# Thinning of semaphore waits and reordering of Scalar-engine stages in the layer-0 edge pipeline and the layer-1 aggregation pipeline

A Trainium2 kernel in raw Bass, reviewed for correctness before it was run.

## The reference

~~~python
import numpy as np
import jax
import jax.numpy as jnp
def _softmax(x, axis=-1):
    return jax.nn.softmax(x, axis=axis)
def _gelu(x):
    return jax.nn.gelu(x, approximate=True)
def _silu(x):
    return jax.nn.silu(x)
def _sigmoid(x):
    return jax.nn.sigmoid(x)
def _layernorm(x, axis=-1, eps=1e-05):
    m = jnp.mean(x, axis=axis, keepdims=True)
    v = jnp.var(x, axis=axis, keepdims=True)
    return (x - m) / jnp.sqrt(v + eps)
def _scatter_add(tgt, idx, src, axis=0):
    return tgt.at[idx].add(src)
def _segment_sum(src, seg, n):
    return jax.ops.segment_sum(src, seg, n)
kernel_name = 'mk_gnn_preln_d2_gnn_r32_42a811'
def setup_inputs(seed: int=0):
    np.random.seed(seed)
    _w = jnp.asarray
    def _rec_inputs():
        import jax
        import jax.numpy as jnp
        _gk = jax.random.key(seed)
        x = -0.0006008 + 1.001 * jax.random.normal(jax.random.fold_in(_gk, 1), (3125, 256), jnp.float32)
        src = jax.random.randint(jax.random.fold_in(_gk, 2), (50000,), 0, 3125, jnp.int32)
        dst = jnp.minimum((3125 * jax.random.uniform(jax.random.fold_in(_gk, 3), (50000,)) ** 2.0).astype(jnp.int32), 99999)
        _o = jnp.argsort(dst, stable=True)
        src = src[_o]
        dst = dst[_o]
        edge_attr_64 = 0.000312547 + 1.00004 * jax.random.normal(jax.random.fold_in(_gk, 11), (50000, 64), jnp.float32)
        edge_type_64 = jax.random.randint(jax.random.fold_in(_gk, 13), (50000,), 0, 64, jnp.int32)
        return (x, src, dst, edge_attr_64, edge_type_64)
    x, src, dst, edge_attr_64, edge_type_64 = _rec_inputs()
    def _L0_gnn_setup():
        import jax, jax.numpy as jnp
        import numpy as np
        N, E, H, DE = (10000, 250000, 256, 64)
        EPS = 1e-05
        def _lin_init(k, fan_in, shape):
            s = 1.0 / np.sqrt(fan_in)
            return jax.random.uniform(k, shape, jnp.float32, -s, s)
        key = jax.random.key(seed)
        ks = jax.random.split(key, 12)
        x = jax.random.normal(ks[0], (N, H), jnp.float32)
        edge_index = jax.random.randint(ks[1], (2, E), 0, N)
        edge_attr = jax.random.normal(ks[2], (E, DE), jnp.float32)
        d_in = H + DE
        W1 = _lin_init(ks[3], d_in, (d_in, H))
        b1 = _lin_init(ks[4], d_in, (H,))
        W2 = _lin_init(ks[5], H, (H, H))
        b2 = _lin_init(ks[6], H, (H,))
        Wg = _lin_init(ks[7], d_in, (d_in, H))
        bg = _lin_init(ks[8], d_in, (H,))
        gamma = jnp.ones((H,), jnp.float32)
        beta = jnp.zeros((H,), jnp.float32)
        return {'x': x, 'edge_index': edge_index, 'edge_attr': edge_attr, 'W1': W1, 'b1': b1, 'W2': W2, 'b2': b2, 'Wg': Wg, 'bg': bg, 'gamma': gamma, 'beta': beta}
    _L0_gnn_all = _L0_gnn_setup()
    _L0_gnn_in = {k: v for k, v in _L0_gnn_all.items() if k in ('W1', 'b1', 'W2', 'b2', 'Wg', 'bg', 'gamma', 'beta')}
    del _L0_gnn_all
    def _L1_gnn_setup():
        import jax, jax.numpy as jnp
        import numpy as np
        N_NODES = 50000
        N_EDGES = 15625
        IN_DIM = 256
        HID = 64
        HEADS = 4
        N_REL = 64
        key = jax.random.key(seed)
        ks = jax.random.split(key, 16)
        s = 0.02
        return {'node_features': jax.random.normal(ks[0], (N_NODES, IN_DIM), jnp.float32), 'edge_index': jax.random.randint(ks[1], (2, N_EDGES), 0, N_NODES, jnp.int32), 'edge_relations': jax.random.randint(ks[2], (N_EDGES,), 0, N_REL, jnp.int32), 'query_emb': jax.random.normal(ks[3], (IN_DIM,), jnp.float32), 'Wq': jax.random.normal(ks[4], (IN_DIM, HID * HEADS), jnp.float32) * s, 'bq': jnp.zeros((HID * HEADS,), jnp.float32), 'Wk': jax.random.normal(ks[5], (IN_DIM, HID * HEADS), jnp.float32) * s, 'bk': jnp.zeros((HID * HEADS,), jnp.float32), 'Wv': jax.random.normal(ks[6], (IN_DIM, HID * HEADS), jnp.float32) * s, 'bv': jnp.zeros((HID * HEADS,), jnp.float32), 'rel_w': jax.random.normal(ks[7], (N_REL, HID), jnp.float32) * s, 'Wo': jax.random.normal(ks[8], (HID * HEADS, IN_DIM), jnp.float32) * s, 'bo': jnp.zeros((IN_DIM,), jnp.float32), 'gamma': jnp.ones((IN_DIM,), jnp.float32), 'beta': jnp.zeros((IN_DIM,), jnp.float32)}
    _L1_gnn_all = _L1_gnn_setup()
    _L1_gnn_in = {k: v for k, v in _L1_gnn_all.items() if k in ('query_emb', 'Wq', 'bq', 'Wk', 'bk', 'Wv', 'bv', 'rel_w', 'Wo', 'bo', 'gamma', 'beta')}
    del _L1_gnn_all
    return {'x': x, 'src': src, 'dst': dst, 'edge_attr_64': edge_attr_64, 'edge_type_64': edge_type_64, 'L0_gnn_W1': _L0_gnn_in['W1'], 'L0_gnn_b1': _L0_gnn_in['b1'], 'L0_gnn_W2': _L0_gnn_in['W2'], 'L0_gnn_b2': _L0_gnn_in['b2'], 'L0_gnn_Wg': _L0_gnn_in['Wg'], 'L0_gnn_bg': _L0_gnn_in['bg'], 'L0_gnn_gamma': _L0_gnn_in['gamma'], 'L0_gnn_beta': _L0_gnn_in['beta'], 'L1_gnn_query_emb': _L1_gnn_in['query_emb'], 'L1_gnn_Wq': _L1_gnn_in['Wq'], 'L1_gnn_bq': _L1_gnn_in['bq'], 'L1_gnn_Wk': _L1_gnn_in['Wk'], 'L1_gnn_bk': _L1_gnn_in['bk'], 'L1_gnn_Wv': _L1_gnn_in['Wv'], 'L1_gnn_bv': _L1_gnn_in['bv'], 'L1_gnn_rel_w': _L1_gnn_in['rel_w'], 'L1_gnn_Wo': _L1_gnn_in['Wo'], 'L1_gnn_bo': _L1_gnn_in['bo'], 'L1_gnn_gamma': _L1_gnn_in['gamma'], 'L1_gnn_beta': _L1_gnn_in['beta']}
def reference(x, src, dst, edge_attr_64, edge_type_64, L0_gnn_W1, L0_gnn_b1, L0_gnn_W2, L0_gnn_b2, L0_gnn_Wg, L0_gnn_bg, L0_gnn_gamma, L0_gnn_beta, L1_gnn_query_emb, L1_gnn_Wq, L1_gnn_bq, L1_gnn_Wk, L1_gnn_bk, L1_gnn_Wv, L1_gnn_bv, L1_gnn_rel_w, L1_gnn_Wo, L1_gnn_bo, L1_gnn_gamma, L1_gnn_beta):
    import jax
    import jax.numpy as jnp
    def _L0_gnn_ref(x, edge_index, edge_attr, W1, b1, W2, b2, Wg, bg, gamma, beta):
        import jax, jax.numpy as jnp
        import numpy as np
        N, E, H, DE = (10000, 250000, 256, 64)
        EPS = 1e-05
        def _lin_init(k, fan_in, shape):
            s = 1.0 / np.sqrt(fan_in)
            return jax.random.uniform(k, shape, jnp.float32, -s, s)
        src, dst = (edge_index[0], edge_index[1])
        ei = jnp.concatenate([x[src], edge_attr], axis=-1)
        core = jnp.maximum(ei @ W1 + b1, 0.0) @ W2 + b2
        gate = jax.nn.sigmoid(ei @ Wg + bg)
        msg = gate * core
        agg = jax.ops.segment_sum(msg, dst, num_segments=x.shape[0])
        out = agg + x
        mu = jnp.mean(out, axis=-1, keepdims=True)
        var = jnp.var(out, axis=-1, keepdims=True)
        out = (out - mu) * jax.lax.rsqrt(var + EPS) * gamma + beta
        return out
    def _L1_gnn_ref(node_features, edge_index, edge_relations, query_emb, Wq, bq, Wk, bk, Wv, bv, rel_w, Wo, bo, gamma, beta):
        import jax, jax.numpy as jnp
        import numpy as np
        N_NODES = 50000
        N_EDGES = 15625
        IN_DIM = 256
        HID = 64
        HEADS = 4
        N_REL = 64
        N = node_features.shape[0]
        D = rel_w.shape[1]
        H = Wq.shape[1] // D
        enh = node_features + 0.1 * query_emb[None, :]
        Q = (enh @ Wq + bq).reshape(N, H, D)
        K = (enh @ Wk + bk).reshape(N, H, D)
        V = (enh @ Wv + bv).reshape(N, H, D)
        src, dst = (edge_index[0], edge_index[1])
        rel = rel_w[edge_relations]
        mod_k = K[src] + 0.2 * rel[:, None, :]
        scores = jnp.einsum('ehd,ehd->eh', Q[dst], mod_k) / D ** 0.5
        seg_max = jax.ops.segment_max(scores, dst, num_segments=N)
        ex = jnp.exp(scores - seg_max[dst])
        denom = jax.ops.segment_sum(ex, dst, num_segments=N)
        w = ex / denom[dst]
        agg = jax.ops.segment_sum(w[:, :, None] * V[src], dst, num_segments=N)
        deg = jax.ops.segment_sum(jnp.ones((src.shape[0],), jnp.float32), dst, num_segments=N)
        msgs = jnp.where(deg[:, None, None] > 0, agg, V)
        out = msgs.reshape(N, H * D) @ Wo + bo
        x = out + node_features
        mu = jnp.mean(x, axis=-1, keepdims=True)
        var = jnp.var(x, axis=-1, keepdims=True)
        return (x - mu) / jnp.sqrt(var + 1e-05) * gamma + beta
    edge_index = jnp.stack([src, dst])
    h = jnp.maximum(_layernorm(x, axis=-1), 0.0)
    x = x + _L0_gnn_ref(h, edge_index, edge_attr_64, L0_gnn_W1, L0_gnn_b1, L0_gnn_W2, L0_gnn_b2, L0_gnn_Wg, L0_gnn_bg, L0_gnn_gamma, L0_gnn_beta)
    h = jnp.maximum(_layernorm(x, axis=-1), 0.0)
    x = x + _L1_gnn_ref(h, edge_index, edge_type_64, L1_gnn_query_emb, L1_gnn_Wq, L1_gnn_bq, L1_gnn_Wk, L1_gnn_bk, L1_gnn_Wv, L1_gnn_bv, L1_gnn_rel_w, L1_gnn_Wo, L1_gnn_bo, L1_gnn_gamma, L1_gnn_beta)
    return x
_drawn_inputs = setup_inputs
def setup_inputs(seed=0):
    import zlib
    import numpy as np
    out = dict(_drawn_inputs(seed))
    spreads = {'L0_gnn_gamma': (1.0, 0.2),
     'L0_gnn_beta': (0.0, 0.1),
     'L1_gnn_bq': (0.0, 0.8),
     'L1_gnn_bk': (0.0, 0.8),
     'L1_gnn_bv': (0.0, 0.429),
     'L1_gnn_bo': (0.0, 0.1),
     'L1_gnn_gamma': (1.0, 0.2),
     'L1_gnn_beta': (0.0, 0.1)}
    factors = {'L0_gnn_bg': 7.728,
     'L1_gnn_query_emb': 8.0,
     'L1_gnn_Wq': 8.0,
     'L1_gnn_Wk': 8.0,
     'L1_gnn_rel_w': 8.0}
    for name, (base, spread) in spreads.items():
        noise = np.random.default_rng([zlib.crc32(name.encode()), seed]).standard_normal(out[name].shape)
        drawn = base * np.exp(spread * noise) if base else spread * noise
        out[name] = jnp.asarray(drawn.astype(out[name].dtype))
    for name, factor in factors.items():
        out[name] = (out[name] * factor).astype(out[name].dtype)
    return out
~~~

## The kernel before

This version passed the check below.

Parts that the change does not touch are left out, as marked.

~~~python
import concourse.bass as bass
from concourse import mybir
from contextlib import ExitStack
NODES, EDGES, HID, EDGE_DIM, RELS, HEADS = 3125, 50000, 256, 64, 64, 4
P = 128
HEAD = HID // HEADS
CHUNK = 256
CHUNKS = -(-EDGES // CHUNK)
WINDOWS = -(-NODES // P)
WPAD = WINDOWS + WINDOWS % 2
BLOCKS = CHUNKS + WINDOWS - 1
HALF_C = CHUNKS // 2
HALF_B = BLOCKS // 2
NO_NODE = 4096
FAR = 8192.0
BIG = 1e30
EPS = 1e-5
SLOTS = 4
RING = 5
SHARES = 32
AGGW = HID + HEADS
assert CHUNKS % 2 == 0 and BLOCKS % SLOTS == 0 and BLOCKS % (2 * RING) == 0
def build(nc, x, src, dst, etype, ea, w1, wg, b_cat, w2, b2, ln0, query_col, wqkv, b_qkv, rel, wo, b_o, ln1, out):
    f32, i32, f32r, bf16 = mybir.dt.float32, mybir.dt.int32, mybir.dt.float32r, mybir.dt.bfloat16
    ALU, ACT, AX = mybir.AluOpType, mybir.ActivationFunctionType, mybir.AxisListType
    ds = bass.ds
    edge_in_tab = nc.dram_tensor("edge_in_tab", (WPAD * P, 2 * HID), f32, kind="Internal").ap()
    kv_tab = nc.dram_tensor("kv_tab", (WPAD * P, 2 * HID), f32, kind="Internal").ap()
    block_values = nc.dram_tensor("block_values", (BLOCKS // 2, P, 2, 2 * HID), f32, kind="Internal").ap()
    row_tab = nc.dram_tensor("row_tab", (BLOCKS, 2 * CHUNK), bf16, kind="Internal").ap()
    ctx = ExitStack()
    with ctx:
        def sem(name):
            return ctx.enter_context(nc.semaphore(name))
        def sems(name, n):
            return [sem(f"{name}{i}") for i in range(n)]
        def sb(where, name, shape, dt):
            return where.enter_context(nc.sbuf_tensor(name, shape, dt))
# ... lines 39 to 107 left out
        with l1:
            agg = sb(l1, "agg", [P, WINDOWS, AGGW], f32)
            exp_col = sb(l1, "exp_col", [P, BLOCKS, 2, HEADS], f32)
            rel_parts = sb(l1, "rel_parts", [P, HID], f32r)
            rel_sb = sb(l1, "rel_sb", [P, HEAD], f32)
# ... lines 113 to 148 left out
            with a3:
                values = sb(a3, "values", [P, RING, 2, 2 * HID], f32)
                weighted = sb(a3, "weighted", [P, RING, 2, AGGW], f32)
                dist1 = sb(a3, "dist1", [P, RING, 2, P], f32)
                hot1 = sb(a3, "hot1", [P, RING, 2, P], f32)
                v_in = sb(a3, "v_in", [P, 2, HID], f32)
                empty = sb(a3, "empty", [P, WINDOWS, HEADS], f32)
# ... lines 156 to 164 left out
        bank = [ctx.enter_context(nc.psum_tensor(f"bank{i}", [P, 512], f32)) for i in range(8)]
        nat_in, x_in, w_in, lw_in, row_out = sem("nat_in"), sem("x_in"), sem("w_in"), sem("lw_in"), sem("row_out")
        pool_step, consts, act_consts = sem("pool_step"), sem("consts"), sem("act_consts")
        d_step, a_step = sem("d_step"), sem("a_step")
        counted, cumulated, sel_ready, rows_ready, off_ready, cols_ready, meta_ready = (
            sem(n) for n in ("counted", "cumulated", "sel_ready", "rows_ready", "off_ready", "cols_ready", "meta_ready"))
        w_hi_done, w_lo_done, wqkv_hi_done, wqkv_lo_done, bo_hi_done, bo_lo_done = (
            sem(n) for n in ("w_hi_done", "w_lo_done", "wqkv_hi_done", "wqkv_lo_done", "bo_hi_done", "bo_lo_done"))
        var_done, std_done, norm_done = sem("var_done"), sem("std_done"), sem("norm_done")
        h_done, ht_ready, ht_hi_done, ht_lo_done, proj_ready, row_ready = (
            sem(n) for n in ("h_done", "ht_ready", "ht_hi_done", "ht_lo_done", "proj_ready", "row_ready"))
        row_stored = sems("row_stored", 2)
        gath_in, ea_arrived = sems("gath_in", SLOTS), sems("ea_arrived", SLOTS)
        idx_done, ea_hi_done, ea_lo_done, z_ready, relu_hi_done, relu_lo_done, gate_done, core_ready = (
            sem(n) for n in ("idx_done", "ea_hi_done", "ea_lo_done", "z_ready", "relu_hi_done", "relu_lo_done",
                             "gate_done", "core_ready"))
        gate_ready, gate_added, msg_done, msg_hi_done, msg_lo_done, dist_done, hot_done, sum_ready, sum_added = (
            sem(n) for n in ("gate_ready", "gate_added", "msg_done", "msg_hi_done", "msg_lo_done", "dist_done", "hot_done",
                             "sum_ready", "sum_added"))
        beta_added, beta1_added, n1_done, scaled_done, x1_done = (
            sem(n) for n in ("beta_added", "beta1_added", "n1_done", "scaled_done", "x1_done"))
        h2_done, ht2_ready, ht2_hi_done, ht2_lo_done, qkv_ready, qkv_done, q_hi_done, q_lo_done = (
            sem(n) for n in ("h2_done", "ht2_ready", "ht2_hi_done", "ht2_lo_done", "qkv_ready", "qkv_done",
                             "q_hi_done", "q_lo_done"))
        kv_stored = sems("kv_stored", 2)
        brow_in, gath1_in = sems("brow_in", SLOTS), sems("gath1_in", SLOTS)
        idx1_done, spread_ready, hot_t_done, key_ready, key_copied, query_ready, prod_done, score_done = (
            sem(n) for n in ("idx1_done", "spread_ready", "hot_t_done", "key_ready", "key_copied", "query_ready",
                             "prod_done", "score_done"))
        srow_ready, local_done, lends_ready, carried, carry_ready, max_done, exp_done, expt_ready, weights_done = (
            sem(n) for n in ("srow_ready", "local_done", "lends_ready", "carried", "carry_ready", "max_done",
                             "exp_done", "expt_ready", "weights_done"))
        values_saved, values_in = sems("values_saved", SLOTS), sems("values_in", RING)
        weighted_done, wsum_done, dist1_done, hot1_done, agg_ready, agg_added = (
            sem(n) for n in ("weighted_done", "wsum_done", "dist1_done", "hot1_done", "agg_ready", "agg_added"))
        v_arrived, y_stored = sems("v_arrived", 2), sems("y_stored", 2)
        ow_in, inv_done, mean_done, mix_done, mt_ready, mt_hi_done, mt_lo_done, o_ready, o_done = (
            sem(n) for n in ("ow_in", "inv_done", "mean_done", "mix_done", "mt_ready", "mt_hi_done", "mt_lo_done",
                             "o_ready", "o_done"))
        x2_normed, x2_scaled, y_done = sem("x2_normed"), sem("x2_scaled"), sem("y_done")
        idx_seen, rel_in, rel_done, agg_zero = sem("idx_seen"), sem("rel_in"), sem("rel_done"), sem("agg_zero")
        def after(engine, signal, n):
            if not isinstance(n, int) or n > 0:
                engine.wait_ge(signal, n)
        def pipeline(engine, stages, count, body, straight=False):
            rounds = count // body
            def step(k, u):
                for stage, lag in stages:
                    if isinstance(k, int) and not 0 <= body * k + u - lag < count:
                        continue
                    stage(k + (u - lag) // body, (u - lag) % body)
            peeled = -(-max(lag for _, lag in stages) // body) + 1
            for k in range(peeled):
                for u in range(body):
                    step(k, u)
            if straight:
# ... lines 221 to 234 left out
        def _(sp):
# ... lines 236 to 255 left out
            def store_rows(k, q):
                sp.wait_ge(row_ready, 2 * k + q + 1)
                sp.dma_start(edge_in_tab[ds((2 * k + q) * P, P), :], node_row[:, q, :]).then_inc(row_stored[q], 16)
            pipeline(sp, [(store_rows, 0)], WPAD, 2)
            def load_edges(k, q):
                b = SLOTS * k + q
                after(sp, ea_lo_done, b - SLOTS + 1)
                c = sp.value_load(chunk_i[0:1, ds(b, 1)], min_val=0, max_val=CHUNKS - 1)
                chunk = ea[ds(c, 1), :, :].rearrange("o d e -> (o d) e")
                for half in range(2):
                    sp.dma_start(ea_in[half * EDGE_DIM:(half + 1) * EDGE_DIM, q, :], chunk).then_inc(ea_arrived[q], 16)
            pipeline(sp, [(load_edges, 0)], BLOCKS, SLOTS)
            sp.wait_ge(sum_added, BLOCKS)
            sp.dma_start(wqkv_sb, wqkv.rearrange("(c p) n -> p c n", p=P)).then_inc(rel_in, 16)
            sp.dma_start(b_qkv_sb[:], b_qkv.to_broadcast([P, 3 * HID])).then_inc(rel_in, 16)
# ... lines 271 to 273 left out
            def store_keys_values(k, q):
                w = 2 * k + q
                sp.wait_ge(qkv_done, w + 1)
                sp.dma_start(kv_tab[ds(w * P, P), :], qkv_row[:, q, 0:2 * HID]).then_inc(kv_stored[q], 16)
            pipeline(sp, [(store_keys_values, 0)], WPAD, 2)
            node_phase_over(sp)
            sp.wait_ge(q_lo_done, WPAD)
            sp.wait_ge(row_out, 32)
            sp.wait_ge(consts, 2)
            def load_block_row(k, q):
                b = SLOTS * k + q
                after(sp, spread_ready, b - SLOTS + 1)
                sp.dma_start(block_row[0:1, q, :, :].rearrange("p k e -> p (k e)"), row_tab[ds(b, 1), :]).then_inc(brow_in[q], 16)
            def save_values(k, q):
                b = SLOTS * k + q
                sp.wait_ge(gath1_in[q], 32 * (k + 1))
                sp.dma_start(block_values[ds(2 * k + q // 2, 1), :, q % 2, :].rearrange("o p (i f) -> (o p) i f", i=2), gath[:, q, :, HID:]).then_inc(values_saved[q], 16)
            pipeline(sp, [(load_block_row, 0), (save_values, 3)], BLOCKS, SLOTS)
            for q in range(SLOTS):
                sp.wait_ge(values_saved[q], 16 * (BLOCKS // SLOTS))
            sp.wait_ge(weights_done, 4)
            def load_values(k, slot):
                pair = RING * k + slot
                after(sp, weighted_done, 2 * (pair - RING + 1))
                sp.dma_start(values[:, slot, :, :], block_values[ds(pair, 1), :, :, :].rearrange("o p j f -> (o p) j f")).then_inc(values_in[slot], 16)
            pipeline(sp, [(load_values, 0)], BLOCKS // 2, RING)
            sp.dma_start(b_o_sb[:], b_o.to_broadcast([2 * SHARES, HID])).then_inc(ow_in, 16)
            for i in range(2):
# ... lines 302 to 313 left out
        def _(pool):
# ... lines 315 to 332 left out
            def gather_blocks(table, arrived, idx_signal, freed, saved=None):
                def one(first, u, half, turn=0):
                    b, q = first + u, u % SLOTS
                    if q == 0:
                        g.tensor_copy(idx[:, half, :, :], src_col[:, ds(b, SLOTS), :]).then_inc(idx_signal, 1)
                    after(pool, freed, b - SLOTS + 1)
                    if saved and not (isinstance(b, int) and b < SLOTS):
# ... lines 340 to 352 left out
            for q in range(2):
                pool.wait_ge(row_stored[q], 16 * (WPAD // 2))
            gather_blocks(edge_in_tab, gath_in, idx_done, gate_added)
            pool.wait_ge(lw_in, 3 * 16)
            g.tensor_tensor(xs[:], xs[:], ln0_sb[:, 1:2, :].to_broadcast([P, WPAD, HID]), ALU.add).then_inc(beta_added, 1)
# ... lines 358 to 376 left out
        def _(act):
            s = nc.scalar
            act.wait_ge(consts, 1)
            s.copy(ident_r[:], ident[:]).then_inc(act_consts, 1)
            s.mul(share[:], ones_c[0:2 * SHARES, 0:P], 1 / SHARES).then_inc(act_consts, 1)
            act.wait_ge(w_in, 9 * 16)
            s.copy(w_node_hi[:], w_node[:]).then_inc(w_hi_done, 1)
            s.copy(w_edge_hi[:], w_edge[:]).then_inc(w_hi_done, 1)
            s.copy(w2_hi[:], w2_sb[:]).then_inc(w_hi_done, 1)
            s.copy(b2_parts[:], b2_sb[:]).then_inc(w_hi_done, 1)
            def normed(done):
                def stage(k, q):
                    w = 2 * k + q
                    s.activation(hs[:, ds(w, 1), :].rearrange("p o f -> p (o f)"),
                                 xs[:, ds(w, 1), :].rearrange("p o f -> p (o f)"), ACT.Relu,
                                 bias=shift[:, ds(w, 1)], scale=rstd[:, ds(w, 1)]).then_inc(done, 1)
                return stage
            def high_rows(k, q):
                w = 2 * k + q
                act.wait_ge(ht_ready, w + 1)
                after(act, proj_ready, w - 1)
                s.copy(ht_hi[:, q, :, :], bank[q][:, 0:HID].rearrange("p (c n) -> p c n", c=2)).then_inc(ht_hi_done, 1)
            act.wait_ge(var_done, 1)
            s.activation(std[:], mean_var[:, :, 1], ACT.Sqrt, bias=eps_col[:]).then_inc(std_done, 1)
            act.wait_ge(norm_done, 1)
            pipeline(act, [(normed(h_done), 0), (high_rows, 1)], WPAD, 2)
            def split_edges(k, q):
                b = SLOTS * k + q
                act.wait_ge(ea_arrived[q], 32 * (k + 1))
                after(act, z_ready, b - SLOTS + 1)
                s.copy(ea_parts[:, q, :], ea_in[:, q, :]).then_inc(ea_hi_done, 1)
            def relu_inner(k, q):
                b = SLOTS * k + q
                act.wait_ge(z_ready, b + 1)
                after(act, core_ready, b - 1)
                s.activation(relu_hi[:, q % 2, :], bank[q % 2][:], ACT.Relu).then_inc(relu_hi_done, 1)
            def gates(k, q):
                b = SLOTS * k + q
                act.wait_ge(gate_added, b + 1)
                after(act, msg_done, b - 1)
                s.activation(gate[:, q % 2, :], gate_in[:, q % 2, :], ACT.Sigmoid).then_inc(gate_done, 1)
            def high_message(k, q):
                b = SLOTS * k + q
                act.wait_ge(msg_done, b + 1)
                after(act, sum_ready, b - 1)
                s.copy(msg_hi[:, q % 2, :, :].rearrange("p i f -> p (i f)"), msg[:, q % 2, :]).then_inc(msg_hi_done, 1)
            def distances(k, q):
                b = SLOTS * k + q
                after(act, hot_done, b - 1)
                for i in range(2):
                    last = s.activation(dist[:, q % 2, i, :], iota_node[:], ACT.Square, bias=rel_col[:, ds(b, 1), i], scale=-1.0)
                last.then_inc(dist_done, 1)
            def one_hot(k, q):
                b = SLOTS * k + q
                act.wait_ge(dist_done, b + 1)
                after(act, sum_ready, b - 1)
                s.activation(hot[:, q % 2, :, :], dist[:, q % 2, :, :], ACT.Relu, bias=one_col[:], scale=-1.0).then_inc(hot_done, 1)
            pipeline(act, [(split_edges, 0), (distances, 3), (relu_inner, 2), (one_hot, 4), (high_message, 4), (gates, 3)], BLOCKS, SLOTS)
            act.wait_ge(var_done, 2)
            s.activation(std[:], mean_var[:, :, 1], ACT.Sqrt, bias=eps_col[:]).then_inc(std_done, 1)
            act.wait_ge(norm_done, 2)
            def norm_messages(k, q):
                w = 2 * k + q
                rows = hs[:, ds(w, 1), :].rearrange("p o f -> p (o f)")
                s.activation(rows, rows, ACT.Identity, bias=shift[:, ds(w, 1)], scale=rstd[:, ds(w, 1)]).then_inc(n1_done, 1)
            pipeline(act, [(norm_messages, 0)], WPAD, 2)
            act.wait_ge(rel_in, 5 * 16)
            s.copy(wqkv_hi[:], wqkv_sb).then_inc(wqkv_hi_done, 1)
            s.copy(wo_hi[:], wo_sb).then_inc(wqkv_hi_done, 1)
            act.wait_ge(var_done, 3)
            s.activation(std[:], mean_var[:, :, 1], ACT.Sqrt, bias=eps_col[:]).then_inc(std_done, 1)
            act.wait_ge(norm_done, 3)
            act.wait_ge(lw_in, 3 * 16)
            for h in range(HEADS):
                last = s.mul(rel_parts[:, h * HEAD:(h + 1) * HEAD], rel_sb[:], 0.2)
            last.then_inc(rel_done, 1)
            s.mul(query_sb[:], query_sb[:], 0.1).then_inc(a_step, 1)
            act.wait_ge(a_step, 1)
            def enhance(k, q):
# ... lines 456 to 458 left out
                for c in range(2):
                    last = s.activation(ht_hi[:, q, c, :], bank[q][:, c * P:(c + 1) * P], ACT.Identity, bias=query_sb[:, c:c + 1])
                last.then_inc(ht2_hi_done, 1)
            def high_parts(k, q):
                w = 2 * k + q
                act.wait_ge(qkv_done, w + 1)
                s.mul(q_hi[:, ds(w, 1), :].rearrange("p o f -> p (o f)"), qkv_row[:, q, 2 * HID:], 1 / HEAD ** 0.5).then_inc(q_hi_done, 1)
            pipeline(act, [(enhance, 1), (normed(h2_done), 0), (high_parts, 3)], WPAD, 2)
            def copy_keys(k, q):
                b = SLOTS * k + q
                act.wait_ge(key_ready, b + 1)
                after(act, prod_done, b - 1)
                s.copy(key_sb[:, q % 2, :, :].rearrange("p i f -> p (i f)"), bank[2 + q % 2][:]).then_inc(key_copied, 1)
            node_phase_over(act)
            pipeline(act, [(copy_keys, 0)], BLOCKS, SLOTS)
            act.wait_ge(max_done, 1)
            flat = m_row[:].rearrange("p r h e -> p (r h e)")
            s.activation(flat, flat, ACT.Exp).then_inc(exp_done, 1)
            def weight_sums(k, q):
                b = 2 * RING * k + q
                after(act, agg_ready, b - RING + 1)
                s.copy(weighted[:, q % RING, :, HID:], exp_col[:, ds(b, 1), :, :].rearrange("p o i h -> p (o i) h")).then_inc(wsum_done, 1)
            def distances1(k, q):
                b = 2 * RING * k + q
                after(act, hot1_done, b - RING + 1)
                for i in range(2):
                    last = s.activation(dist1[:, q % RING, i, :], iota_node[:], ACT.Square, bias=rel_col[:, ds(b, 1), i], scale=-1.0)
                last.then_inc(dist1_done, 1)
            def one_hot1(k, q):
                b = 2 * RING * k + q
                act.wait_ge(dist1_done, b + 1)
                after(act, agg_ready, b - RING + 1)
                s.activation(hot1[:, q % RING, :, :], dist1[:, q % RING, :, :], ACT.Relu, bias=one_col[:], scale=-1.0).then_inc(hot1_done, 1)
            act.wait_ge(weights_done, 4)
            pipeline(act, [(distances1, 0), (one_hot1, 2), (weight_sums, 2)], BLOCKS, 2 * RING)
            act.wait_ge(ow_in, 3 * 16)
            s.copy(b_o_parts[:], b_o_sb[:]).then_inc(bo_hi_done, 1)
            for w in range(WINDOWS):
                act.wait_ge(mt_ready, w + 1)
                after(act, o_ready, w - 1)
                s.copy(ht_hi[:, w % 2, :, :], bank[w % 2][:, 0:HID].rearrange("p (c n) -> p c n", c=2)).then_inc(mt_hi_done, 1)
            act.wait_ge(var_done, 4)
            s.activation(std[:, 0:WINDOWS], mean_var[:, 0:WINDOWS, 1], ACT.Sqrt, bias=eps_col[:]).then_inc(std_done, 1)
            act.wait_ge(norm_done, 4)
            for w in range(WINDOWS):
                s.activation(hs[:, w, :], hs[:, w, :], ACT.Identity, bias=shift[:, w:w + 1], scale=rstd[:, w:w + 1]).then_inc(x2_normed, 1)
        @block.vector
        def _(dve):
            v = nc.vector
            steps = [0]
            def step(ins):
                steps[0] += 1
                ins.then_inc(d_step, 1)
                dve.wait_ge(d_step, steps[0])
            dve.wait_ge(nat_in, 4 * 16)
            dve.wait_ge(consts, 1)
# ... lines 515 to 548 left out
            def row_statistics(rows, w):
                v.bn_stats(stats[:, ds(w, 1), :].rearrange("p o s -> p (o s)"), rows[:, ds(w, 1), :].rearrange("p o f -> p (o f)"))
            def aggregate_statistics(n):
                step(v.engine_nop())
# ... lines 553 to 555 left out
            def statistics(rows):
                pipeline(dve, [(lambda k, q: row_statistics(rows, 2 * k + q), 0)], WPAD, 2)
                aggregate_statistics(WPAD)
            def scale_and_shift(n):
# ... lines 560 to 570 left out
            def add_bias(k, q):
# ... lines 572 to 575 left out
                v.tensor_tensor(node_row[:, q, :], bank[2 + q][:], b_cat_sb[:], ALU.add).then_inc(row_ready, 1)
            pipeline(dve, [(low_rows, 0), (add_bias, 1)], WPAD, 2)
            def low_edges(k, q):
                b = SLOTS * k + q
# ... lines 580 to 582 left out
            def low_relu(k, q):
                b = SLOTS * k + q
                dve.wait_ge(relu_hi_done, b + 1)
                v.scalar_tensor_tensor(relu_lo[:, q % 2, :], in0=bank[q % 2][:], scalar=0.0, in1=relu_hi[:, q % 2, :],
                                       op0=ALU.max, op1=ALU.subtract).then_inc(relu_lo_done, 1)
            def add_gate(k, q):
                b = SLOTS * k + q
# ... lines 590 to 592 left out
                v.tensor_tensor(gate_in[:, q % 2, :].rearrange("p (i f) -> p i f", i=2),
                                bank[2 + q % 2][:].rearrange("p (i f) -> p i f", i=2), gath[:, q, :, HID:],
                                ALU.add).then_inc(gate_added, 1)
            def message(k, q):
                b = SLOTS * k + q
                dve.wait_ge(core_ready, b + 1)
                dve.wait_ge(gate_done, b + 1)
                after(dve, msg_lo_done, b - 1)
                v.tensor_tensor(msg[:, q % 2, :], bank[4 + q % 2][:], gate[:, q % 2, :], ALU.mult).then_inc(msg_done, 1)
            def low_message(k, q):
                b = SLOTS * k + q
# ... lines 604 to 606 left out
            def add_sums(k, q):
                b = SLOTS * k + q
                dve.wait_ge(sum_ready, b + 1)
                after(dve, sum_added, b)
                w = dve.value_load(win_i[0:1, ds(b, 1)], min_val=0, max_val=WINDOWS - 1)
                rows = hs[:, ds(w, 1), :].rearrange("p o f -> p (o f)")
                v.tensor_tensor(rows, rows, bank[6 + q % 2][:, 0:HID], ALU.add).then_inc(sum_added, 1)
            pipeline(dve, [(message, 3), (low_relu, 2), (add_gate, 2), (low_edges, 0), (low_message, 3), (add_sums, 4)],
                     BLOCKS, SLOTS)
            dve.wait_ge(sum_added, BLOCKS)
            statistics(hs)
            scale_and_shift(2)
# ... lines 619 to 746 left out
            for r in range(2):
                for i in range(2):
                    dve.wait_ge(expt_ready, 2 * r + i + 1)
                    v.tensor_copy(exp_col[:, r * HALF_B:(r + 1) * HALF_B, i, :].rearrange("p b h -> p h b"),
                                  bank[2 * r + i][:, 0:HEADS * HALF_B].rearrange("p (h b) -> p h b", h=HEADS)).then_inc(weights_done, 1)
            dve.wait_ge(weights_done, 4)
            def weight_values(k, q):
                b = 2 * RING * k + q
                dve.wait_ge(values_in[q // 2], 16 * (k + 1))
                after(dve, agg_ready, b - RING + 1)
                last = v.tensor_tensor(
                    weighted[:, q % RING, :, 0:HID].rearrange("p i (h d) -> p i h d", h=HEADS),
                    values[:, q // 2, q % 2, :].rearrange("p (i h d) -> p i h d", i=2, h=HEADS),
                    exp_col[:, ds(b, 1), :, :].rearrange("p o i h -> p i h o").to_broadcast([P, 2, HEADS, HEAD]), ALU.mult)
                last.then_inc(weighted_done, 1)
            def add_agg(k, q):
                b = 2 * RING * k + q
                dve.wait_ge(agg_ready, b + 1)
                after(dve, agg_added, b)
                w = dve.value_load(win_i[0:1, ds(b, 1)], min_val=0, max_val=WINDOWS - 1)
                rows = agg[:, ds(w, 1), :].rearrange("p o f -> p (o f)")
                v.tensor_tensor(rows, rows, bank[q % RING][:, 0:AGGW], ALU.add).then_inc(agg_added, 1)
            dve.wait_ge(agg_zero, 1)
            pipeline(dve, [(weight_values, 0), (add_agg, 3)], BLOCKS, 2 * RING)
            dve.wait_ge(agg_added, BLOCKS)
            step(v.tensor_scalar(empty[:], agg[:, :, HID:], 0.0, None, ALU.is_equal))
            step(v.tensor_tensor(denom[:], agg[:, :, HID:], empty[:], ALU.add))
# ... lines 774 to 809 left out
        def _(pe):
# ... lines 811 to 855 left out
                    last.then_inc(ready, 1)
                return stage
            def three_products(to, q, hi, lo, cols, stop=True):
                for c in range(2):
                    mm(to, ht_hi[:, q, c, :], hi[:, c, cols], c == 0, False)
                    mm(to, ht_hi[:, q, c, :], lo[:, c, cols], False, False)
                    last = mm(to, ht_lo[:, q, c, :], hi[:, c, cols], False, stop and c == 1)
                return last
            def project_nodes(k, q):
                w = 2 * k + q
                pe.wait_ge(ht_lo_done, w + 1)
                after(pe, row_ready, w - 1)
                three_products(bank[2 + q][:], q, w_node_hi, w_node_lo, slice(0, 2 * HID)).then_inc(proj_ready, 1)
            pe.wait_ge(w_lo_done, 2)
            pipeline(pe, [(transpose_rows(hs, h_done, ht_lo_done, ht_ready), 0), (project_nodes, 1)], WPAD, 2, straight=True)
            pe.wait_ge(row_ready, WPAD)
            pe.wait_ge(act_consts, 2)
            def edge_inputs(k, q):
                b = SLOTS * k + q
                pe.wait_ge(gath_in[q], 32 * (k + 1))
                pe.wait_ge(ea_lo_done, b + 1)
                after(pe, relu_lo_done, b - 1)
                for m in range(2):
                    to = bank[q % 2][:, m * CHUNK:(m + 1) * CHUNK]
                    for i in range(2):
                        tr(to[:, i * P:(i + 1) * P], gath[:, q, i, m * P:(m + 1) * P], i == 0, False)
                    mm(to, w_edge_hi[:, m * P:(m + 1) * P], ea_parts[:, q, :], False, False)
                    last = mm(to, w_edge_lo[:, m * P:(m + 1) * P], ea_parts[:, q, :], False, True)
                last.then_inc(z_ready, 1)
                after(pe, gate_added, b - 1)
                for i in range(2):
                    to = bank[2 + q % 2][:, i * HID:(i + 1) * HID]
                    mm(to, ea_parts[:, q, i * P:(i + 1) * P], w_edge_hi[:, HID:], True, False)
                    last = mm(to, ea_parts[:, q, i * P:(i + 1) * P], w_edge_lo[:, HID:], False, True)
                last.then_inc(gate_ready, 1)
            def core(k, q):
                b = SLOTS * k + q
                pe.wait_ge(relu_lo_done, b + 1)
                after(pe, msg_done, b - 1)
                for i in range(2):
                    to = bank[4 + q % 2][:, i * HID:(i + 1) * HID]
                    mm(to, share[:], b2_parts[:], True, False)
                    for c in range(2):
                        tile = slice(c * CHUNK + i * P, c * CHUNK + (i + 1) * P)
                        mm(to, relu_hi[:, q % 2, tile], w2_hi[:, c, :], False, False)
                        mm(to, relu_hi[:, q % 2, tile], w2_lo[:, c, :], False, False)
                        last = mm(to, relu_lo[:, q % 2, tile], w2_hi[:, c, :], False, c == 1)
                last.then_inc(core_ready, 1)
            def sum_messages(k, q):
                b = SLOTS * k + q
                pe.wait_ge(msg_lo_done, b + 1)
                pe.wait_ge(hot_done, b + 1)
                after(pe, sum_added, b - 1)
                to = bank[6 + q % 2][:, 0:HID]
                for i in range(2):
                    mm(to, hot[:, q % 2, i, :], msg_hi[:, q % 2, i, :], i == 0, False)
                    last = mm(to, hot[:, q % 2, i, :], msg_lo[:, q % 2, i, :], False, i == 1)
                last.then_inc(sum_ready, 1)
            pipeline(pe, [(edge_inputs, 0), (sum_messages, 3), (core, 1)], BLOCKS, SLOTS)
            pe.wait_ge(sum_added, BLOCKS)
            pe.wait_ge(rel_in, 5 * 16)
            def project_qkv(k, q):
                w = 2 * k + q
                pe.wait_ge(ht2_lo_done, w + 1)
                after(pe, qkv_done, w - 1)
                three_products(bank[2 + q][:], q, wqkv_hi, wqkv_lo, slice(0, 2 * HID))
                three_products(bank[4 + q][:, 0:HID], q, wqkv_hi, wqkv_lo, slice(2 * HID, 3 * HID)).then_inc(qkv_ready, 1)
            pe.wait_ge(wqkv_lo_done, 1)
            pipeline(pe, [(transpose_rows(hs, h2_done, ht2_lo_done, ht2_ready), 0), (project_qkv, 1)], WPAD, 2, straight=True)
            pe.wait_ge(qkv_done, WPAD)
            pe.wait_ge(q_lo_done, WPAD)
            pe.wait_ge(rel_done, 2)
            pe.wait_ge(consts, 2)
            def spread_row(k, q):
# ... lines 930 to 933 left out
            def keys_and_queries(k, q):
# ... lines 935 to 943 left out
                after(pe, prod_done, b - 1)
                w = pe.value_load(win_i[0:1, ds(b, 1)], min_val=0, max_val=WINDOWS - 1)
                for i in range(2):
                    to = bank[4 + q % 2][:, i * HID:(i + 1) * HID]
                    for table in (q_hi, q_lo):
                        last = mm(to, hot_t[:, q % 2, 0, i * P:(i + 1) * P], table[:, ds(w, 1), :].rearrange("p o f -> p (o f)"),
                                  table is q_hi, table is q_lo)
                last.then_inc(query_ready, 1)
            pipeline(pe, [(spread_row, 0), (keys_and_queries, 1)], BLOCKS, SLOTS)
            pe.wait_ge(score_done, BLOCKS)
            for r in range(2):
                for h in range(HEADS):
                    for i in range(2):
                        at = (h % 2) * CHUNK + i * P
                        last = tr(bank[2 * r + h // 2][0:HALF_B, at:at + P], exp_col[:, r * HALF_B:(r + 1) * HALF_B, i, h])
            last.then_inc(srow_ready, 1)
            pe.wait_ge(local_done, 1)
            for i, e in enumerate((0, CHUNK - 1)):
                for r in range(2):
                    last = mm(bank[4 + i][0:HEADS, r * HALF_B:(r + 1) * HALF_B], m_row[:, r, :, e], ident[0:HALF_B, 0:HALF_B], True, True)
            last.then_inc(lends_ready, 1)
            pe.wait_ge(carried, 1)
            for r in range(2):
                for i in range(2):
                    at = (2 * r + i) * HEADS
                    last = mm(bank[6][0:HALF_B, at:at + HEADS], carry[:, i, r * HALF_B:(r + 1) * HALF_B], ident[0:HEADS, 0:HEADS], True, True)
            last.then_inc(carry_ready, 1)
            pe.wait_ge(exp_done, 1)
            for r in range(2):
                for i in range(2):
                    for h in range(HEADS):
                        last = nc.tensor.matmul(bank[2 * r + i][:, h * HALF_B:(h + 1) * HALF_B], lhsT=m_row[:, r, h, i * P:(i + 1) * P],
                                                rhs=ident[0:HALF_B, 0:HALF_B], is_transpose=True, start=True, stop=True)
                    last.then_inc(expt_ready, 1)
            pe.wait_ge(weights_done, 4)
            def aggregate(k, q):
                b = 2 * RING * k + q
                pe.wait_ge(hot1_done, b + 1)
                pe.wait_ge(wsum_done, b + 1)
                pe.wait_ge(weighted_done, b + 1)
                after(pe, agg_added, b - RING + 1)
                for i in range(2):
                    last = mm(bank[q % RING][:, 0:AGGW], hot1[:, q % RING, i, :], weighted[:, q % RING, i, :], i == 0, i == 1)
                last.then_inc(agg_ready, 1)
            pipeline(pe, [(aggregate, 0)], BLOCKS, 2 * RING)
            pe.wait_ge(agg_added, BLOCKS)
            pe.wait_ge(bo_lo_done, 1)
            for w in range(WINDOWS + 2):
                if w < WINDOWS:
                    q = w % 2
                    pe.wait_ge(mix_done, w + 1)
                    after(pe, mt_lo_done, w - 1)
                    for c in range(2):
                        last = tr(bank[q][:, c * P:(c + 1) * P], agg[:, w, c * P:(c + 1) * P], c == 0, c == 1)
                    last.then_inc(mt_ready, 1)
                if w >= 2:
                    q = w % 2
                    pe.wait_ge(mt_lo_done, w - 1)
                    after(pe, o_done, w - 3)
                    to = bank[2 + q][:, 0:HID]
                    three_products(to, q, wo_hi, wo_lo, slice(0, HID), stop=False)
                    mm(to, share[:], b_o_parts[:], False, True).then_inc(o_ready, 1)
def kernel(x, src, dst, edge_attr_64, edge_type_64, L0_gnn_W1, L0_gnn_b1, L0_gnn_W2, L0_gnn_b2, L0_gnn_Wg, L0_gnn_bg,
# ... lines 1007 to 1043 left out
    args = [nc.dram_tensor(f"in_{name}", a.shape, mb.dt.from_np(a.dtype), kind="ExternalInput").ap() for name, a in arrays.items()]
    result = nc.dram_tensor("out_x", (NODES, HID), mb.dt.float32, kind="ExternalOutput").ap()
# ... lines 1046 to 1049 left out
~~~

## The change

The change shortens the Tensor engine's instruction stream in two of the loops over 220 blocks, the layer-0 edge pipeline and the layer-1 aggregation pipeline, and the Scalar engine's in the second of these. Buffer-free waits are dropped where an earlier wait, together with in-order execution of the signalling engine, already gives the same guarantee. `weight_sums` moves ahead of `one_hot1`, so that `hot1_done` covers both writes and `wsum_done` can go. In layer 0, `one_hot` moves ahead of `distances`, so a finished distance tile is used before the engine waits for newer work.

~~~diff
--- before.py
+++ after.py
@@ -194,10 +194,10 @@
         srow_ready, local_done, lends_ready, carried, carry_ready, max_done, exp_done, expt_ready, weights_done = (
             sem(n) for n in ("srow_ready", "local_done", "lends_ready", "carried", "carry_ready", "max_done",
                              "exp_done", "expt_ready", "weights_done"))
         values_saved, values_in = sems("values_saved", SLOTS), sems("values_in", RING)
-        weighted_done, wsum_done, dist1_done, hot1_done, agg_ready, agg_added = (
-            sem(n) for n in ("weighted_done", "wsum_done", "dist1_done", "hot1_done", "agg_ready", "agg_added"))
+        weighted_done, dist1_done, hot1_done, agg_ready, agg_added = (
+            sem(n) for n in ("weighted_done", "dist1_done", "hot1_done", "agg_ready", "agg_added"))
         v_arrived, y_stored = sems("v_arrived", 2), sems("y_stored", 2)
         ow_in, inv_done, mean_done, mix_done, mt_ready, mt_hi_done, mt_lo_done, o_ready, o_done = (
             sem(n) for n in ("ow_in", "inv_done", "mean_done", "mix_done", "mt_ready", "mt_hi_done", "mt_lo_done",
                              "o_ready", "o_done"))
@@ -430,9 +430,9 @@
                 b = SLOTS * k + q
                 act.wait_ge(dist_done, b + 1)
                 after(act, sum_ready, b - 1)
                 s.activation(hot[:, q % 2, :, :], dist[:, q % 2, :, :], ACT.Relu, bias=one_col[:], scale=-1.0).then_inc(hot_done, 1)
-            pipeline(act, [(split_edges, 0), (distances, 3), (relu_inner, 2), (one_hot, 4), (high_message, 4), (gates, 3)], BLOCKS, SLOTS)
+            pipeline(act, [(split_edges, 0), (one_hot, 4), (distances, 3), (relu_inner, 2), (high_message, 4), (gates, 3)], BLOCKS, SLOTS)
             act.wait_ge(var_done, 2)
             s.activation(std[:], mean_var[:, :, 1], ACT.Sqrt, bias=eps_col[:]).then_inc(std_done, 1)
             act.wait_ge(norm_done, 2)
             def norm_messages(k, q):
@@ -476,22 +476,20 @@
             s.activation(flat, flat, ACT.Exp).then_inc(exp_done, 1)
             def weight_sums(k, q):
                 b = 2 * RING * k + q
                 after(act, agg_ready, b - RING + 1)
-                s.copy(weighted[:, q % RING, :, HID:], exp_col[:, ds(b, 1), :, :].rearrange("p o i h -> p (o i) h")).then_inc(wsum_done, 1)
+                s.copy(weighted[:, q % RING, :, HID:], exp_col[:, ds(b, 1), :, :].rearrange("p o i h -> p (o i) h"))
             def distances1(k, q):
                 b = 2 * RING * k + q
-                after(act, hot1_done, b - RING + 1)
                 for i in range(2):
                     last = s.activation(dist1[:, q % RING, i, :], iota_node[:], ACT.Square, bias=rel_col[:, ds(b, 1), i], scale=-1.0)
                 last.then_inc(dist1_done, 1)
             def one_hot1(k, q):
                 b = 2 * RING * k + q
                 act.wait_ge(dist1_done, b + 1)
-                after(act, agg_ready, b - RING + 1)
                 s.activation(hot1[:, q % RING, :, :], dist1[:, q % RING, :, :], ACT.Relu, bias=one_col[:], scale=-1.0).then_inc(hot1_done, 1)
             act.wait_ge(weights_done, 4)
-            pipeline(act, [(distances1, 0), (one_hot1, 2), (weight_sums, 2)], BLOCKS, 2 * RING)
+            pipeline(act, [(distances1, 0), (weight_sums, 2), (one_hot1, 2)], BLOCKS, 2 * RING)
             act.wait_ge(ow_in, 3 * 16)
             s.copy(b_o_parts[:], b_o_sb[:]).then_inc(bo_hi_done, 1)
             for w in range(WINDOWS):
                 act.wait_ge(mt_ready, w + 1)
@@ -873,26 +871,23 @@
             def edge_inputs(k, q):
                 b = SLOTS * k + q
                 pe.wait_ge(gath_in[q], 32 * (k + 1))
                 pe.wait_ge(ea_lo_done, b + 1)
-                after(pe, relu_lo_done, b - 1)
                 for m in range(2):
                     to = bank[q % 2][:, m * CHUNK:(m + 1) * CHUNK]
                     for i in range(2):
                         tr(to[:, i * P:(i + 1) * P], gath[:, q, i, m * P:(m + 1) * P], i == 0, False)
                     mm(to, w_edge_hi[:, m * P:(m + 1) * P], ea_parts[:, q, :], False, False)
                     last = mm(to, w_edge_lo[:, m * P:(m + 1) * P], ea_parts[:, q, :], False, True)
                 last.then_inc(z_ready, 1)
-                after(pe, gate_added, b - 1)
                 for i in range(2):
                     to = bank[2 + q % 2][:, i * HID:(i + 1) * HID]
                     mm(to, ea_parts[:, q, i * P:(i + 1) * P], w_edge_hi[:, HID:], True, False)
                     last = mm(to, ea_parts[:, q, i * P:(i + 1) * P], w_edge_lo[:, HID:], False, True)
                 last.then_inc(gate_ready, 1)
             def core(k, q):
                 b = SLOTS * k + q
                 pe.wait_ge(relu_lo_done, b + 1)
-                after(pe, msg_done, b - 1)
                 for i in range(2):
                     to = bank[4 + q % 2][:, i * HID:(i + 1) * HID]
                     mm(to, share[:], b2_parts[:], True, False)
                     for c in range(2):
@@ -904,9 +899,8 @@
             def sum_messages(k, q):
                 b = SLOTS * k + q
                 pe.wait_ge(msg_lo_done, b + 1)
                 pe.wait_ge(hot_done, b + 1)
-                after(pe, sum_added, b - 1)
                 to = bank[6 + q % 2][:, 0:HID]
                 for i in range(2):
                     mm(to, hot[:, q % 2, i, :], msg_hi[:, q % 2, i, :], i == 0, False)
                     last = mm(to, hot[:, q % 2, i, :], msg_lo[:, q % 2, i, :], False, i == 1)
@@ -978,11 +972,9 @@
             pe.wait_ge(weights_done, 4)
             def aggregate(k, q):
                 b = 2 * RING * k + q
                 pe.wait_ge(hot1_done, b + 1)
-                pe.wait_ge(wsum_done, b + 1)
                 pe.wait_ge(weighted_done, b + 1)
-                after(pe, agg_added, b - RING + 1)
                 for i in range(2):
                     last = mm(bank[q % RING][:, 0:AGGW], hot1[:, q % RING, i, :], weighted[:, q % RING, i, :], i == 0, i == 1)
                 last.then_inc(agg_ready, 1)
             pipeline(pe, [(aggregate, 0)], BLOCKS, 2 * RING)
~~~

## The check

The check is the build for the chip, then a run in the instruction-level simulator with its race detector on. The run must end, and the outputs must be finite and agree with the reference within bounds. The ways it can end:

A. it passes
B. a data race: two accesses to the same memory (SBUF, PSUM or DRAM) that nothing orders, a PSUM bank conflict among them
C. a semaphore race: a wait that different increments can meet, or an increment or clear that is not ordered with a wait and can change what the wait sees
D. deadlock or hang: instructions wait on each other for ever, whether the build finds the cycle, the simulator stops, or the run times out
E. NaN or inf turns up in an output or on the way
F. wrong values: finite, but they differ from the reference by more than the check allows
G. a read of memory that was never written or still holds another tile's data, or an access out of bounds
H. the build refuses the kernel: no space, an operand or instruction that the hardware rules do not allow, or a check of the builder such as low-precision accumulation
I. the chip stops the program with an error

## The review, before the run

Sizes: CHUNKS = 196, WINDOWS = 25, BLOCKS = 220, SLOTS = 4, RING = 5. At pipeline step t, a stage with lag L handles block t-L, in list order.

**Premise.** Most removals need one engine's later increment to prove that its earlier instructions have completed. The passing version already relies on this. `distances` signals only with `last.then_inc(dist_done, 1)` after two activations. PE groups signal on their last matmul. `bn_stats` results are covered by `step(v.engine_nop())`.

**Banks 0/1 (z).** `edge_inputs(b)` overwrites what `low_relu(b-2)` read and needs `relu_lo_done >= b-1`. `core(b-2)` ran at PE step b-1 and waited for exactly b-1. `low_relu` itself waits on `relu_hi_done`, so the ACT read is covered too. Safe.

**Banks 2/3 (gate).** `gate_added >= b-1` is needed. `edge_inputs(b)` waits `ea_lo_done >= b+1`, raised by `low_edges(b)` at DVE step b. `add_gate(b-2)` stands earlier in that same step. Safe, but it depends on the order inside the DVE list.

**Banks 4/5 (core).** `message(b-2)` runs at DVE step b+1. `core(b)` waits for `low_relu(b)` at DVE step b+2. Safe.

**Banks 6/7 (sums).** `add_sums(b-2)` runs at DVE step b+2. `sum_messages(b)` waits for `low_message(b)` at DVE step b+3. Safe.

**Banks 0–4 in `aggregate`.** `add_agg(b-5)` runs at DVE step b-2. `weight_values(b)` runs at step b, and `weighted_done >= b+1` is still awaited. Safe.

**`weighted[..., HID:]`.** `weight_sums(b)` keeps `after(act, agg_ready, b - RING + 1)`, which covers reuse of the slot. It now precedes `one_hot1(b)` at the same lag, so `hot1_done >= b+1` covers its write. DVE writes only columns 0:HID.

**`hot1`.** `one_hot1(b)` lost its `agg_ready` wait, but `weight_sums(b)` makes the same wait just before it on ACT. Both stages have lag 2, so peeled and drained rounds skip them together.

**`dist1`: the doubtful place.** `distances1(b)` no longer waits `hot1_done >= b-4`. Its slot was read by `one_hot1(b-5)` at ACT step b-3.
- The latest self-wait before step b is in `one_hot1(b-3)`: `dist1_done >= b-2`. It proves `distances1(b-3)`, which stands before `one_hot1(b-5)` in step b-3.
- The latest `agg_ready` wait is for b-7, which proves only `one_hot1(b-8)`.

No semaphore therefore closes this pair, and it misses by one position. What remains is a write-after-read on one strict-FIFO engine, with eight ACT instructions between the two. The Trainium skill's Vector-engine page reports the unsafe same-engine case as read-after-write; its PSUM page calls the ScalarE queue strict FIFO. The values cannot go wrong if execution is in order. A detector that demands a semaphore for same-engine write-after-read would report it, and the old code's self-waits (`hot_done`, `msg_lo_done`) leave that possible.

**Layer-0 ACT order.** `one_hot(t-4)` needs `distances(t-4)` from step t-1. `distances` keeps `after(act, hot_done, b - 1)`. `one_hot(t-4)` also waits for `sum_messages(t-6)`. That needs PE and DVE step t-3, which in turn need ACT only up to step t-2 (`high_message(t-6)`). No cycle.

**Semaphores.** `wsum_done` disappears from the declaration, the increment and the wait together. No visible use remains. Every other count is unchanged: 220 increments for each stage signal.

**Numerics, shapes, dtypes, space.** No operand changes, and no new read of unwritten memory.

Least trust: `distances1` without its `hot1_done` wait. The FIFO argument favours a pass.

A 57, B 36, C 1, D 2, E 0, F 1, G 1, H 2, I 0.

Forecast: A.

## The result

The version failed with a data race.

~~~text
RaceCondition: Single-core race (core 0)
WRITE(dist1) without proper synchronization with prior op READ(dist1) which is Activation instruction #1967, but this WRITE is only synchronized with Activation instructions through #1965.
Prior Instruction I-1565 : ACT Activation wait:S[dist1_done]>=1 out=[dt.float32@hot1_set:[[1280, 128], [1, 256]]] in=[dt.float32@dist1_set:[[1280, 128], [1, 256]], dt.float32@one_col_set:[[1, 128], [1, 1]], -1, 0] func=ActivationFunctionType.Relu  update:S[hot1_done]++1
Current Instruction I-1576 : ACT Activation out=[dt.float32@dist1_set:[[1280, 128], [1, 128]]] in=[dt.float32@iota_node_set:[[128, 128], [1, 128]], dt.float32@rel_col_set+10:[[440, 128], [2, 1]], -1, 0] func=ActivationFunctionType.Square 
~~~

## The repair

A later version passed the same check. Against the failing version:

~~~diff
--- before.py
+++ after.py
@@ -474,18 +474,19 @@
             act.wait_ge(max_done, 1)
             flat = m_row[:].rearrange("p r h e -> p (r h e)")
             s.activation(flat, flat, ACT.Exp).then_inc(exp_done, 1)
             def weight_sums(k, q):
                 b = 2 * RING * k + q
                 after(act, agg_ready, b - RING + 1)
                 s.copy(weighted[:, q % RING, :, HID:], exp_col[:, ds(b, 1), :, :].rearrange("p o i h -> p (o i) h"))
             def distances1(k, q):
                 b = 2 * RING * k + q
+                after(act, hot1_done, b - RING + 1)
                 for i in range(2):
                     last = s.activation(dist1[:, q % RING, i, :], iota_node[:], ACT.Square, bias=rel_col[:, ds(b, 1), i], scale=-1.0)
                 last.then_inc(dist1_done, 1)
             def one_hot1(k, q):
                 b = 2 * RING * k + q
                 act.wait_ge(dist1_done, b + 1)
                 s.activation(hot1[:, q % RING, :, :], dist1[:, q % RING, :, :], ACT.Relu, bias=one_col[:], scale=-1.0).then_inc(hot1_done, 1)
             act.wait_ge(weights_done, 4)
             pipeline(act, [(distances1, 0), (weight_sums, 2), (one_hot1, 2)], BLOCKS, 2 * RING)
~~~

## Why

**The fault.** The change removed `after(act, hot1_done, b - RING + 1)` from `distances1`. `dist1` has RING = 5 slots, so `distances1(b)` overwrites the slot that `one_hot1(b-5)` read. Both run on ACT, and no remaining semaphore wait proves that read complete.

**Which trips.** The prior instruction carries `wait:S[dist1_done]>=1`, so it is `one_hot1` of block 0. The current instruction reads `rel_col_set+10`. At two columns per block that is block 5, half i = 0, writing slot 0 of `dist1`. Block 5 is the first reuse of a slot.

**The count.** Write D for `distances1` (two activations), S for `weight_sums` and H for `one_hot1`. The list order is D with lag 0, S with lag 2, H with lag 2:

- step 2: D(0+2) twice, S(0), H(0), which waits `dist1_done >= 1`
- step 3: D(3) twice, S(1), H(1), which waits `dist1_done >= 2`
- step 4: D(4) twice, S(2), H(2), which waits `dist1_done >= 3`
- step 5: D(5), the write

The strongest ACT self-wait before D(5) is `dist1_done >= 3`. It proves the second activation of D(2). That instruction is followed by S(0) and then H(0). The message agrees: the read is #1967 and the proof ends at #1965, so S(0) is #1966.

No other engine closes the gap. `weight_sums` waits on `agg_ready` only from block 5, and its block 3 comes after D(5) in step 5. In later trips the last such wait before D(b) is from S(b-3), for `agg_ready >= b-7`. It proves only H(b-8), while H(b-5) is needed. By this count, on the printed lines, the pair is open for every b from 5 on; the tool printed the first.

**The repair.** It is one added line, the removed wait put back. For block 5 it requires `hot1_done >= 1`. Only `one_hot1` raises that semaphore, once per block and in order, so the wait proves H(0) complete. For any b it proves H(b-5). This orders the pair by a real completion signal, so it is a cure and not a way of silencing the check.

**What is not involved.** The repair leaves the rest of the change in place and the check passes. That covers the dropped PE waits on banks 0 to 7, the removed `wsum_done`, the dropped `agg_ready` wait in `one_hot1` and the new order in layer 0. Moving `weight_sums` ahead of `one_hot1` only widened the miss from one instruction to two; by the same count the old order would also have left it open.

**Another way, not run.** Listing `one_hot1` ahead of `distances1`, still after `weight_sums`, would let H(b-2) prove D(b-2) before D(b). H(b-4) would then stand before D(b-2) in its step, and H(b-5) would be covered without the extra wait.

The evidence does not show whether the values would have come out wrong.

## On a chip

Nothing shown says that it does harm on a chip. The Trainium skill's PSUM page calls the ScalarE queue strict FIFO, and eight ACT instructions stand between the read and the write; the same-engine hazard that its Vector-engine page measured is a read after a write, not a write after a read. No run on a chip is shown, so the objection rests on the checker alone.

## The review in hindsight

The review found the exact pair and the exact missing proof, and wrote that "No semaphore therefore closes this pair". It then chose A because "The FIFO argument favours a pass". That step leaned, without support, on the detector accepting queue order on one engine as ordering for a write after a read, a doubt the review itself had raised.

The code spoke against it. In layer 0, `distances` writes `dist` and `one_hot` reads it, both on ACT, and the changed version still kept `after(act, hot_done, b - 1)`. The passing version held the twin wait in `distances1`. Both are ACT waiting on ACT for a buffer that only ACT touches in the printed code, with no visible purpose there if queue order counted. The review mentioned such self-waits but weighed them below FIFO.

One slip: "it misses by one position". In the new order `weight_sums` stands between, so the miss is two instructions, as #1965 and #1967 show. The closing of the bank waits, of `wsum_done` and of the layer-0 order was right: the repaired version keeps them and passes.

## What to carry to other kernels

When a wait is removed as redundant, name the remaining wait that proves the same instruction complete, and count its position in the unrolled stream. Here a proof that ended two instructions short was a race to this detector. It applies to a write after a read on a single engine too: queue order alone did not satisfy it. The lags and the order of stages within a step decide how far an engine's self-wait reaches, so recount after any reordering.
